# A change to a kernel

A Trainium2 kernel in raw Bass. Each change is traced through the code before it is run; then its result is given, and at the end why.

## The inputs

From the reference program:

~~~python
kernel_name = 'mk_decoder_postln_d1_seqx_r4_95dfd9'
~~~

The reference program's inputs, by name, type and shape:

~~~text
x: float32 [16, 256, 512]
ctx_2048: float32 [16, 256, 512]
L0_attn_Wq: float32 [512, 512]
L0_attn_Wk: float32 [512, 512]
L0_attn_Wv: float32 [512, 512]
L0_attn_Wo: float32 [512, 512]
L0_attn_bo: float32 [512]
L0_attn_lq1: float32 [16]
L0_attn_lq2: float32 [16]
L0_attn_lk1: float32 [16]
L0_attn_lk2: float32 [16]
L0_xattn_decay: float32 [1, 16, 1]
L0_ffn_W_fc: float32 [2048, 512]
L0_ffn_W_proj: float32 [512, 2048]
~~~

## The kernel

This version passes the check below. Parts that the changes do not touch are left out, as marked.

~~~python
from contextlib import ExitStack
import concourse.bass as bass
from concourse import mybir
import numpy as np
F32 = mybir.dt.float32
F32R = mybir.dt.float32r
BF16 = mybir.dt.bfloat16
I32 = mybir.dt.int32
ALU = mybir.AluOpType
ACT = mybir.ActivationFunctionType
AX = mybir.AxisListType.X
P = 128
B, S, D = 16, 256, 512
T = B * S
SB = 512
NSB = T // SB
TT = SB // P
KC = D // P
H = 16
HD = D // H
QD = HD // 2
LANES = P // H
G = SB // LANES
# ... lines 24 to 30 left out
QSCALE = float(QD) ** -0.5
# ... lines 32 to 36 left out
def at(i, per, k):
    return i * per + k
def later(i):
    return not (isinstance(i, int) and i == 0)
# ... lines 41 to 48 left out
def program(nc, x_in, ctx_in, wq, wk, wv, wo, bo, lq1, lq2, lk1, lk2, decay, w_fc, w_proj, out):
    x_t = x_in.rearrange("b s d -> (b s) d").rearrange("(i t p) d -> i p t d", i=NSB, p=P)
# ... lines 51 to 54 left out
    q_scr = nc.dram_tensor("q_scr", [NSB, LANES, D, G], F32, kind="Internal").ap()
    k_scr = nc.dram_tensor("k_scr", [NSB, LANES, D, G], F32, kind="Internal").ap()
    v_scr = nc.dram_tensor("v_scr", [NSB, LANES, D, G], F32, kind="Internal").ap()
    d_scr = nc.dram_tensor("d_scr", [P, H * G], F32, kind="Internal").ap()
    o_scr = nc.dram_tensor("o_scr", [NSB, LANES, D, G], F32, kind="Internal").ap()
# ... lines 60 to 62 left out
    with ExitStack() as stack:
        def sem(name):
            return stack.enter_context(nc.semaphore(name))
# ... lines 66 to 84 left out
        row_max = sb("s", "row_max", [P, 2, G // 2], F32)
        row_sum = sb("s", "row_sum", [P, 2, G // 2], F32)
        row_inv = sb("s", "row_inv", [P, 2, G // 2], F32)
        o_ms = sb("s", "o_ms", [P, G], F32)
        o_rs = sb("s", "o_rs", [P, G], F32)
        nt1 = sb("s", "nt1", [P, G], F32)
        nt2 = sb("s", "nt2", [P, G], F32)
# ... lines 92 to 112 left out
        qbd = sb("y", "qbd", [P, LANES, H, G], F32)
        dbd = sb("z", "dbd", [P, LANES, H, G], F32)
        k2 = sb("c", "k2", [P, 2 * H, G], F32)
        v2 = sb("c", "v2", [P, HD, G], F32)
        sc = sb("c", "sc", [P, 2, G // 2, 2 * H], F32)
        p1 = sb("c", "p1", [P, H, G], F32)
        p2 = sb("c", "p2", [P, H, G // 2], F32)
        diff = sb("c", "diff", [P, H, G], F32)
        o_sb = sb("c", "o_sb", [P, HD, G], F32)
        o_sq = sb("c", "o_sq", [P, 2, SB], F32)
# ... lines 123 to 131 left out
        xb = sb("x", "xb", [P, TT, D], F32)
# ... lines 133 to 148 left out
        ps_f = stack.enter_context(nc.psum_tensor("ps_f", [P, 2, 512], F32))
        ps_s = stack.enter_context(nc.psum_tensor("ps_s", [P, 4, 512], F32))
        ps_o = stack.enter_context(nc.psum_tensor("ps_o", [P, 512], F32))
        ps_t = stack.enter_context(nc.psum_tensor("ps_t", [P, 512], F32))
# ... lines 153 to 168 left out
        s_neg, s_y, s_max, s_cap = sem("s_neg"), sem("s_y"), sem("s_max"), sem("s_cap")
# ... lines 170 to 172 left out
        av_cp, av_sq = sem("av_cp"), sem("av_sq")
# ... lines 174 to 185 left out
        ot_ld, xb_ld, cx_ld = sem("ot_ld"), sem("xb_ld"), sem("cx_ld")
        ot_hi, ot_lo = sem("ot_hi"), sem("ot_lo")
        xb_bias = sem("xb_bias")
        cx_ps, cx_sq = sem("cx_ps"), sem("cx_sq")
        scanned = sem("scanned")
        rs_ps = sem("rs_ps")
        op_ps = sem("op_ps")
        y_done, y_st = sem("y_done"), sem("y_st")
# ... lines 194 to 196 left out
        x2_done = sem("x2_done")
        x2_cp = sem("x2_cp")
        xx_ps, xx_hi, xx_lo = sem("xx_ps"), sem("xx_hi"), sem("xx_lo")
# ... lines 200 to 215 left out
            return w[:, m, k, :] if m < 3 else wo_st[:, part, k, :]
        def rsqrt(step, y, x, t1, t2):
            step(nc.vector.tensor_scalar(y.bitcast(I32), x.bitcast(I32), -0.5, RSQRT_MAGIC, ALU.mult, ALU.add))
            for _ in range(3):
                step(nc.vector.tensor_tensor(t1, y, y, ALU.mult))
                step(nc.vector.scalar_tensor_tensor(out=t2, in0=t1, scalar=-0.5, in1=x, op0=ALU.mult, op1=ALU.mult))
                step(nc.vector.scalar_tensor_tensor(out=y, in0=t2, scalar=1.5, in1=y, op0=ALU.add, op1=ALU.mult))
        CUTS_2 = [0, 5, 10, 15, 20, 29, 33, 37, 42, 46, 51, 55, 60, 64]
        CUTS_1 = [0, 0, 0, 7, 13, 20, 26, 33, 39, 46, 52, 58, 64]
# ... lines 225 to 236 stand in the diff
            for i in range(3):
                body(i, i >= 2, i >= 1, False)
            with eng.Fori(3, NSB) as i:
                body(i, True, True, True)
        LAG = 3
        AT_CTX = [2, 3, 4, 5]
        AT_PROJ = [4, 5, 6, 7]
        AT_SCAN = [9, 10, 11, 12]
        def phase_b(eng, body):
# ... lines 246 to 251 left out
        def _(sp):
            for m, w in enumerate((wq, wk, wv, wo)):
                sp.dma_start(w_raw[:, m, :, :], w.rearrange("(c p) d -> p c d", p=P)).then_inc(wraw_ld[m], 16)
                if m == 1:
                    sp.dma_start(xa[:], x_t[0]).then_inc(xa_ld, 16)
            for n, l in enumerate((lq1, lk1, lq2, lk2)):
                sp.dma_start(lvec[:, n, :], l.rearrange("(a n) -> a n", a=1).to_broadcast([P, QD])).then_inc(lam_ld, 16)
            dec_v = decay.rearrange("a (k q) c -> q (a c) k", q=4)
            for q in range(4):
                sp.dma_start(dec[32 * q:32 * (q + 1), :], dec_v[q].to_broadcast([32, KC]),
                             allow_slow_non_contiguous=True).then_inc(dec_ld, 16)
            for part in range(2):
                sp.wait_ge(wtr_hi, 16)
                sp.wait_ge(wtr_lo, 16)
                sp.dma_start(wo_scr[part], wo_st[:, part, :, :].bitcast(F32)).then_inc(wo_wr, 16)
            def hold(*waits):
                for n, (signal, value) in enumerate(waits):
                    if n and not isinstance(value, int):
                        sp.sem_inc(passed, 1)
                    sp.wait_ge(signal, value)
            def f_written(i, chunks):
                return [(f_wr[n % 3], at(i, 64, 16 * (n // 3 + 1))) for n in chunks]
            def q_load(i, s):
                for t in range(LANES):
                    sp.dma_start(qbd[H * t:H * (t + 1), t, :, :],
                                 q_scr[i, t, s * 256:(s + 1) * 256, :].rearrange("(d a) g -> d a g", a=H)
                                 ).then_inc(qbd_ld, 16)
            def k2_load(i):
                sp.dma_start(k2[:], k_scr[i].rearrange("t (d h) g -> (t d) h g", h=2 * H)).then_inc(k2_ld, 16)
            def v2_load(i):
                hold(*([(av_ps, at(i, 4, 0))] if later(i) else []),
                     *f_written(i, (9, 10, 11)))
                sp.dma_start(v2[:], v_scr[i].rearrange("t (h e) g -> (t h) e g", e=HD)).then_inc(v2_ld, 16)
            def first_half_load(i):
                hold((s_ps, at(i, 4, 0)) if later(i) else (zeroed, 2), *f_written(i, (0, 1, 5, 6, 7)))
                k2_load(i)
                q_load(i, 0)
            def second_half_load(i):
                hold((s_ps, at(i, 4, 2)), *f_written(i, (2, 3)))
                q_load(i, 1)
            def diff_write(i):
                hold((s_diff, at(i, 2, 2)))
                sp.dma_start(d_scr, diff[:].rearrange("p h g -> p (h g)")).then_inc(d_wr, 16)
            def dbd_load(i):
                hold((d_wr, at(i, 16, 16)))
                for t in range(LANES):
                    sp.dma_start(dbd[H * t:H * (t + 1), t, :, :],
                                 d_scr[H * t:H * (t + 1), :].rearrange("a (h g) -> h a g", g=G)
                                 ).then_inc(dbd_ld, 16)
            def o_write(i):
                hold((o_done, i + 1))
                sp.dma_start(o_scr[i].rearrange("t (a e) g -> (t a) e g", e=HD), o_sb[:]).then_inc(o_wr, 16)
            def w2_write(i):
                for r in range(2):
                    hold((wt_ev, at(i, 4, r + 3)))
                    sp.dma_start(w2_scr[:, bass.ds(i * 2 + r, 1), :],
                                 w_st[:, r:r + 1, :]).then_inc(wt_wr[r], 16)
            def body(i, do_2, do_1, do_o, last=False):
                if do_2:
                    v2_load(i - 2)
                if not later(i):
                    sp.dma_start(w_in[:].rearrange("p (r d) -> p r d", d=D), fc_t[i]).then_inc(wt_ld, 16)
                if not last:
                    hold((xt_ps, at(i, 4, 4)))
                    sp.dma_start(xa[:], x_t[i + 1]).then_inc(xa_ld, 16)
                if do_1:
                    first_half_load(i - 1)
                if later(i):
                    hold((wt_ps, at(i, 4, 0)))
                    sp.dma_start(w_in[:].rearrange("p (r d) -> p r d", d=D), fc_t[i]).then_inc(wt_ld, 16)
# ... lines 322 to 329 left out
                hold((wt_ps, at(i, 4, 2)))
                sp.dma_start(w_in[:].rearrange("p (b n) -> p b n", b=4), proj_t[i]).then_inc(wt_ld, 16)
                for r in range(2):
                    hold((wt_ev, at(i, 4, r + 1)))
                    sp.dma_start(w1_scr[:, :, bass.ds(i * 256 + r * P, P)],
# ... lines 335 to 337 left out
            with sp.Fori(3, NSB - 1) as i:
                body(i, True, True, True)
            body(NSB - 1, True, True, True, last=True)
            def ot_load(i):
                for c in range(KC):
                    sp.dma_start(ot[:, c, :].rearrange("p (t g) -> p t g", g=G),
                                 o_scr[i, :, c * P:(c + 1) * P, :].rearrange("t p g -> p t g")).then_inc(ot_ld, 16)
            def load_first(i):
                sp.dma_start(cx[:], ctx_t[i]).then_inc(cx_ld, 16)
                ot_load(i)
            hold((f_ps, at(NSB, 12, 0)), (wo_wr, 32), (o_wr, 16))
            load_first(0)
            sp.dma_start(woh[:].bitcast(F32), wo_scr[0]).then_inc(wo_ld, 16)
            sp.dma_start(wol[:].bitcast(F32), wo_scr[1]).then_inc(wo_ld, 16)
            w2_write(NSB - 1)
            hold(*f_written(NSB - 1, (9, 10, 11)), *((w, at(NSB, 32, 0)) for w in wt_wr))
            sp.dma_start(bob[:], bo.rearrange("(a n) -> a n", a=1).to_broadcast([P, D])).then_inc(bo_ld, 16)
            sp.dma_start(xb[:], x_t[0]).then_inc(xb_ld, 16)
            v2_load(NSB - 2)
            o_write(NSB - 3)
            first_half_load(NSB - 1)
# ... lines 359 to 364 stand in the diff
            hold((s_ps, at(NSB, 4, 0)))
            for half in (slice(0, 2), slice(2, 4)):
# ... lines 367 to 376 stand in the diff
            o_write(NSB - 1)
            def body_b(i, prep, fin):
                if fin:
                    hold((o2_done, at(i, TT, 0)))
                    sp.dma_start(out_t[i - 1], res[:]).then_inc(out_wr, 16)
                if prep:
                    hold((ot_hi, i + 2), (ot_lo, i + 2), (cx_ps, at(i, TT, 2 * TT)))
                    load_first(i + 2)
                    hold((x2_done, at(i, TT, 2 * TT)))
                    sp.dma_start(xb[:], x_t[i + 2]).then_inc(xb_ld, 16)
            body_b(0, True, False)
            with sp.Fori(1, NSB - 2) as i:
# ... lines 389 to 391 left out
            hold((o2_done, at(NSB, TT, 0)))
            sp.dma_start(out_t[NSB - 1], res[:]).then_inc(out_wr, 16)
            sp.wait_ge(out_wr, 16 * NSB)
        @block.tensor
        def _(pe):
            pe.wait_ge(id_set, 2)
            for n in range(16):
# ... lines 399 to 403 left out
                for c in range(KC):
                    last = nc.tensor.transpose(ps_s[:, n % 4, c * P:(c + 1) * P],
                                               w_raw[:, n // 4, c, (n % 4) * P:(n % 4 + 1) * P], ident[:])
                last.then_inc(wtr_ps, 1)
            pe.wait_ge(wtr_hi, 16)
            pe.wait_ge(wtr_lo, 16)
            def x_transpose(i, t):
                if t == 0:
                    pe.wait_ge(xa_ld, at(i, 16, 16))
                    if later(i):
                        pe.wait_ge(wt_ev, at(i - 1, 4, 2))
                elif t == 1:
                    if later(i):
# ... lines 417 to 420 left out
                for k in range(KC):
                    last = nc.tensor.transpose(x_bank(t)[:, k * P:(k + 1) * P], xa[:, t, k * P:(k + 1) * P], ident[:])
                last.then_inc(xt_ps, 1)
            def project(i, n, beside):
                if n >= 2 or later(i):
# ... lines 426 to 430 left out
                for k in range(KC):
                    for w, xx in ((wh, xth), (wh, xtl), (wl, xth)):
                        last = nc.tensor.matmul(ps_f[:, n % 2, :], w[:, n // 4, k, cols], xx[:, k, :],
                                                start=(k == 0 and xx is xth and w is wh),
                                                stop=(k == KC - 1 and w is wl))
                    if k == KC - 1:
                        last.then_inc(f_ps, 1)
                    beside(k)
            def scores(i, c, first, end):
                if first == 0:
                    if c % 2 == 0:
                        pe.wait_ge(qbd_ld, at(i, 256, 128 * (c // 2 + 1)))
                    if c == 0:
# ... lines 444 to 451 stand in the diff
                for g in range(first, end):
                    gg = (c % 2) * (G // 2) + g
                    last = nc.tensor.matmul(bank[:, g, :], qbd[:, :, :, gg].rearrange("p a b -> p (a b)"),
                                            k2[:, :, gg], start=True, stop=True)
                if end == G // 2:
                    last.then_inc(s_ps, 1)
            def mix(i, c, first, end):
                if first == 0:
                    if c == 0:
                        pe.wait_ge(dbd_ld, at(i, 128, 128))
                        pe.wait_ge(v2_ld, at(i, 16, 16))
                        if isinstance(i, int) and i == NSB - 2:
# ... lines 464 to 479 stand in the diff
                    last.then_inc(av_ps, 1)
            def w_transpose(i, u, r):
                pe.wait_ge(wt_ev, at(i, 4, 2 * u + r))
                if r == 0:
                    tiles = TT if u == 0 or isinstance(i, int) and i == NSB - 1 else 2 * TT
                    pe.wait_ge(xt_hi, at(i, TT, tiles))
                    pe.wait_ge(xt_lo, at(i, TT, tiles))
                pe.wait_ge(wt_qs, at(i, 2, u + 1))
                for k in range(4):
# ... lines 489 to 492 left out
                    last = nc.tensor.transpose(ps_t[:, k * P:(k + 1) * P], src, ident[:])
                last.then_inc(wt_ps, 1)
            def woven_scores(i, half, first, end):
                for c in range(2):
                    a, b = max(first - 32 * c, 0), min(end - 32 * c, 32)
                    if a < b:
                        scores(i, 2 * half + c, a, b)
            def woven_mix(i, first, end):
                mix(i, first // 16, first % 16, (end - 1) % 16 + 1)
            def body(i, do_2, do_1, do_o):
# ... lines 503 to 508 left out
                for n in range(12):
                    def beside(k):
# ... lines 511 to 516 left out
                        if n >= 9 and do_2:
                            part = 4 * (n - 9) + k
                            woven_mix(i - 2, CUTS_M[part], CUTS_M[part + 1])
# ... lines 520 to 522 left out
                    if n in W_SECOND and later(i):
                        w_transpose(i - 1, 1, W_SECOND.index(n))
            phase_a(pe, body)
            def ctx_transpose(i, t):
                if t == 0:
                    pe.wait_ge(cx_ld, at(i, 16, 16))
                    if not later(i):
                        pe.wait_ge(wt_ev, at(NSB, 4, 0))
                    elif not (isinstance(i, int) and i == 1):
                        pe.wait_ge(m_step, at(i - 2, M_STEPS, 1))
                else:
                    pe.wait_ge(cx_sq, at(i, TT, t))
                for k in range(KC):
                    last = nc.tensor.transpose(ps_t[:, k * P:(k + 1) * P], cx[:, t, k * P:(k + 1) * P], ident[:])
                last.then_inc(cx_ps, 1)
            def out_project(i, t, beside=None):
# ... lines 539 to 549 stand in the diff
                    pe.wait_ge(y_done, 1)
                rows = slice(t * P, (t + 1) * P)
                for k in range(KC):
                    for a, w in ((oth, woh), (oth, wol), (otl, woh)):
                        last = nc.tensor.matmul(proj_bank(i, t), a[:, k, rows], w[:, k, :],
                                                start=(k == 0 and w is woh and a is oth),
                                                stop=(k == KC - 1 and a is otl))
                    if k == KC - 1:
                        last.then_inc(op_ps, 1)
                    if beside:
                        beside(k)
            def scan_transpose(i, t):
# ... lines 562 to 566 left out
                for k in range(KC):
                    last = nc.tensor.transpose(ps_t[:, k * P:(k + 1) * P], kv[:, k, t * P:(t + 1) * P], ident[:])
                last.then_inc(rs_ps, 1)
            def x2_transpose(i, t):
                bank = x2_bank(i, t)
                pe.wait_ge(x2_done, at(i, TT, TT))
                if t == 0:
                    pe.wait_ge(z_done, at(i, TT, TT))
                if t == 1:
                    pe.wait_ge(y_done, at(i, TT, TT))
                if t >= 2:
                    pe.wait_ge(xx_hi, at(i, TT, t - 1))
                    pe.wait_ge(xx_lo, at(i, TT, t - 1))
                for k in range(KC):
                    last = nc.tensor.transpose(bank[:, k * P:(k + 1) * P], x2n[:, t, k * P:(k + 1) * P], ident[:])
                last.then_inc(xx_ps, 1)
            def up(i, j):
                if j == 0:
                    if not later(i):
                        pe.wait_ge(w1_ld, 32)
                    pe.wait_ge(xx_hi, at(i, TT, TT))
                    pe.wait_ge(xx_lo, at(i, TT, TT))
                if j >= 2 or later(i):
                    pe.wait_ge(r_done, at(i, HC, j - 1))
                for k in range(KC):
                    for xx in (x2h, x2l):
                        last = nc.tensor.matmul(ps_f[:, j % 2, :], w1[:, k, j * P:(j + 1) * P], xx[:, k, :],
                                                start=(k == 0 and xx is x2h), stop=(k == KC - 1 and xx is x2l))
                last.then_inc(f1_ps, 1)
            def down(i, j):
                pe.wait_ge(hh_done, at(i, HC, j + 1))
                pe.wait_ge(hl_done, at(i, HC, j + 1))
                if j == 0 and later(i):
                    pe.wait_ge(f2_ev, at(i, TT, 0))
                if not later(i) and j % (HC // 2) == 0:
                    pe.wait_ge(w2_ld[j // (HC // 2)], 16)
                for t in range(TT):
                    for a in (hh, hl):
                        last = nc.tensor.matmul(ps_s[:, t, :], a[:, j % 4, t * P:(t + 1) * P], w2[:, j, :],
                                                start=(j == 0 and a is hh), stop=(j == HC - 1 and a is hl))
                last.then_inc(f2_ps, 1)
            def mean_square(i):
                if not later(i):
                    pe.wait_ge(const_ok, 1)
                pe.wait_ge(ha_done, at(i, HC - 1, HC - 1))
                if isinstance(i, int) and i == NSB - 1:
                    pe.wait_ge(m_step, at(i, M_STEPS, 0))
                for t in range(TT):
                    last = nc.tensor.matmul(ps_t[:, t:t + 1], h_acc[:, t * P:(t + 1) * P], ones[:],
                                            start=True, stop=True)
                last.then_inc(ms_ps, 1)
            for n in range(5):
                scores(NSB - 2, 2, 6 * n, 6 * n + (8 if n == 4 else 6))
# ... lines 620 to 623 left out
            for t in range(2):
                out_project(0, t, lambda k: scores(NSB - 2, 3, 16 * t + 4 * k, 16 * t + 4 * (k + 1)))
            ctx_transpose(0, 3)
            for t in range(2, TT):
                out_project(0, t)
            for c in (0, 1):
                scores(NSB - 1, c, 0, G // 2)
            mix(NSB - 2, 0, 0, G // 4)
            mix(NSB - 2, 1, 0, G // 4)
# ... lines 633 to 647 stand in the diff
                    if j == 0 and fin:
                        mean_square(i - 1)
                    if j >= LAG:
                        down(i, j - LAG)
# ... lines 652 to 658 stand in the diff
                for j in range(HC - LAG, HC):
                    if prep and j < HC - 1:
                        x2_transpose(i + 1, 2 * (j - HC + LAG))
                        x2_transpose(i + 1, 2 * (j - HC + LAG) + 1)
                    down(i, j)
            phase_b(pe, body_b)
            mean_square(NSB - 1)
        @block.scalar
        def _(act):
            for n in range(16):
                act.wait_ge(wtr_ps, n + 1)
                m, k = n // 4, n % 4
                for high, raw in zip(weight_columns(m, weight_part(m, k, wh, 0), True),
                                     weight_columns(m, ps_s[:, k, :], False)):
                    last = nc.scalar.activation(high, raw, ACT.Copy, scale=QSCALE if m == 0 else 1.0)
                last.then_inc(wtr_hi, 1)
            act.wait_ge(lam_step, 2)
            nc.scalar.activation(lexp[:], lsum[:], ACT.Exp).then_inc(lam_exp, 1)
            def x_upper(i, t):
                act.wait_ge(xt_ps, at(i, TT, t + 1))
                if t == 0 and later(i):
# ... lines 680 to 682 left out
            def f_copy(i, n):
                act.wait_ge(f_ps, at(i, 12, n + 1))
                if n >= 3 or later(i):
                    act.wait_ge(f_wr[n % 3], at(i, 64, 16 * (n // 3)))
                nc.scalar.activation(f_sb[:, n % 3, :], ps_f[:, n % 2, :], ACT.Copy).then_inc(f_ev, 1)
                act.wait_ge(f_ev, at(i, 12, n + 1))
                act.dma_start((q_scr, k_scr, v_scr)[n // 4][i, :, (n % 4) * P:(n % 4 + 1) * P, :]
                              .rearrange("t f g -> f t g"),
                              f_sb[:, n % 3, :].rearrange("p (t g) -> p t g", g=G)).then_inc(f_wr[n % 3], 16)
            def exps(i, c):
                act.wait_ge(s_sub, at(i, 4, c + 1))
                nc.scalar.activation(sc[:, c % 2, :, :], sc[:, c % 2, :, :], ACT.Exp).then_inc(s_exp, 1)
            def mixed(i, c):
# ... lines 696 to 706 stand in the diff
                    act.wait_ge(wt_pn, at(i, 2, 1))
                elif later(i):
                    act.wait_ge(wt_pn, at(i, 2, 0))
                nc.scalar.activation(w_b[:], w_in[:], ACT.Copy).then_inc(wt_b, 1)
            def w_copy(i, u, r):
                act.wait_ge(wt_ps, at(i, 4, 2 * u + r + 1))
                if u == 1 or later(i):
                    act.wait_ge(wt_wr[r], at(i, 32, 16 * u))
                nc.scalar.activation(w_st[:, r, :], ps_t[:], ACT.Copy).then_inc(wt_ev, 1)
            def body(i, do_2, do_1, do_o):
                for t in range(TT):
                    x_upper(i, t)
                if do_2:
                    exps(i - 2, 2)
                for n in range(12):
                    if do_2 and n >= 9:
                        mixed(i - 2, n - 9)
                    f_copy(i, n)
                    if do_2 and n == 2:
                        exps(i - 2, 3)
                    if n in W_FIRST:
                        w_copy(i, 0, W_FIRST.index(n))
                    if do_1 and n == 6:
                        exps(i - 1, 0)
# ... lines 731 to 734 left out
                    if do_1 and n == 8:
                        exps(i - 1, 1)
                    if n in W_SECOND and later(i):
                        w_copy(i - 1, 1, W_SECOND.index(n))
                if do_2:
                    mixed(i - 2, 3)
# ... lines 741 to 743 left out
            def out_upper(i):
                act.wait_ge(ot_ld, at(i, 64, 64))
                if later(i):
                    act.wait_ge(op_ps, at(i, TT, 0))
                nc.scalar.activation(oth[:], ot[:], ACT.Copy).then_inc(ot_hi, 1)
            def ctx_square(i, t):
                act.wait_ge(cx_ps, at(i, TT, t + 1))
                if t == 0 and later(i):
                    act.wait_ge(rs_ps, at(i, TT, 0))
                nc.scalar.activation(kv[:, :, t * P:(t + 1) * P], ps_t[:].rearrange("p (k t) -> p k t", k=KC),
                                     ACT.Square).then_inc(cx_sq, 1)
            def x2_upper(i, t):
                act.wait_ge(xx_ps, at(i, TT, t + 1))
                if t == 0 and later(i):
                    act.wait_ge(f1_ps, at(i, HC, 0))
                nc.scalar.activation(x2h[:, :, t * P:(t + 1) * P],
                                     x2_bank(i, t).rearrange("p (k t) -> p k t", k=KC),
                                     ACT.Copy).then_inc(xx_hi, 1)
            def hidden(i, j):
                act.wait_ge(f1_ps, at(i, HC, j + 1))
                if j >= 1 or later(i):
                    act.wait_ge(h_done, at(i, HC, j))
                nc.scalar.activation(r_sb[:], ps_f[:, j % 2, :], ACT.Relu).then_inc(r_done, 1)
                act.wait_ge(r_done, at(i, HC, j + 1))
                if j >= 4 or later(i):
                    act.wait_ge(hh_done, at(i, HC, j - 3))
                    act.wait_ge(hl_done, at(i, HC, j - 3))
                    act.wait_ge(hq_done, at(i, HC, j - 3))
                nc.scalar.activation(h_sb[:, j % 4, :], r_sb[:], ACT.Square).then_inc(h_done, 1)
                act.wait_ge(h_done, at(i, HC, j + 1))
# ... lines 774 to 782 stand in the diff
            exps(NSB - 1, 0)
# ... lines 784 to 804 stand in the diff
                    if j == 6:
                        act.wait_ge(x2_done, at(i, TT, TT))
                        if fin:
                            act.wait_ge(o1_done, at(i, TT, 0))
                        else:
                            act.wait_ge(o_wr, at(NSB, 16, 0))
                        nc.scalar.activation(x2c[:], x2n[:], ACT.Copy).then_inc(x2_cp, 1)
                if prep:
                    for t in range(TT):
# ... lines 814 to 817 left out
                for t in range(TT):
                    nc.scalar.activation(res[:, t, :], ps_s[:, t, :], ACT.Copy).then_inc(f2_ev, 1)
            phase_b(act, body_b)
        @block.vector
        def _(v):
            for n in range(16):
# ... lines 824 to 826 left out
                for low, high, raw in zip(weight_columns(m, weight_part(m, k, wl, 1), True),
                                          weight_columns(m, weight_part(m, k, wh, 0), True),
                                          weight_columns(m, ps_s[:, k, :], False)):
                    last = nc.vector.scalar_tensor_tensor(out=low, in0=raw, scalar=QSCALE if m == 0 else 1.0,
                                                          in1=high.bitcast(F32), op0=ALU.mult, op1=ALU.subtract)
                last.then_inc(wtr_lo, 1)
# ... lines 833 to 848 left out
            def soft_first(i, c):
                y = sc[:, c % 2, :, :]
                mx = row_max[:, c % 2, :]
                bank = ps_s[:, 2 * (c % 2):2 * (c % 2) + 2, :].rearrange("p b (g h) -> p (b g) h", h=2 * H)
                v.wait_ge(s_ps, at(i, 4, c + 1))
                nc.vector.tensor_scalar(y, bank, 0.0, -FMAX, ALU.min, ALU.max).then_inc(s_neg, 1)
                v.wait_ge(s_neg, at(i, 4, c + 1))
                nc.vector.scalar_tensor_tensor(out=y, in0=bank, scalar=0.0, in1=y, op0=ALU.max,
                                               op1=ALU.add).then_inc(s_y, 1)
                v.wait_ge(s_y, at(i, 4, c + 1))
                nc.vector.tensor_reduce(out=mx, in_=y, op=ALU.max, axis=AX).then_inc(s_max, 1)
                v.wait_ge(s_max, at(i, 4, c + 1))
                nc.vector.tensor_scalar(mx, mx, FMAX, None, ALU.min).then_inc(s_cap, 1)
                v.wait_ge(s_cap, at(i, 4, c + 1))
                nc.vector.scalar_tensor_tensor(out=y, in0=y, scalar=FMAX,
                                               in1=mx.unsqueeze(2).to_broadcast([P, G // 2, 2 * H]),
                                               op0=ALU.min, op1=ALU.subtract).then_inc(s_sub, 1)
            def soft_second(i, c):
                s, gh = c // 2, c % 2
                groups = slice(gh * (G // 2), (gh + 1) * (G // 2))
# ... lines 869 to 876 left out
                if s == 0:
                    nc.vector.tensor_tensor(p1[:, :, groups], kept, inv.unsqueeze(1).to_broadcast([P, H, G // 2]),
# ... lines 879 to 883 left out
                nc.vector.tensor_tensor(p2[:], kept, inv.unsqueeze(1).to_broadcast([P, H, G // 2]),
                                        ALU.mult).then_inc(s_p2, 1)
                v.wait_ge(s_p2, at(i, 2, gh + 1))
                if gh == 0 and later(i):
# ... lines 888 to 890 left out
            def square_sum(i, c):
                v.wait_ge(av_sq, at(i, 4, c + 1))
                nc.vector.tensor_reduce(out=o_ms[:, c * 16:(c + 1) * 16],
                                        in_=o_sq[:, c % 2, :].rearrange("p (g e) -> p g e", e=HD), op=ALU.add,
                                        axis=AX).then_inc(o_red, 1)
            def rms_scale(i):
# ... lines 897 to 902 left out
                step(nc.vector.tensor_scalar(o_ms[:], o_ms[:], 1.0 / HD, LN_EPS, ALU.mult, ALU.add))
# ... lines 904 to 906 left out
                v.wait_ge(av_cp, at(i, 4, 4))
                nc.vector.tensor_tensor(o_sb[:], o_sb[:], o_rs[:].unsqueeze(1).to_broadcast([P, HD, G]),
                                        ALU.mult).then_inc(o_done, 1)
            def w_signs(i, u):
# ... lines 911 to 920 left out
                elif later(i):
# ... lines 922 to 928 left out
            def body(i, do_2, do_1, do_o):
                for t in range(TT):
                    x_lower(i, t)
                if do_2:
                    soft_first(i - 2, 2)
                if do_o:
                    rms_scale(i - 3)
                if do_2:
                    soft_first(i - 2, 3)
# ... lines 938 to 940 left out
                if do_1:
                    soft_first(i - 1, 0)
                    soft_second(i - 1, 0)
                    soft_first(i - 1, 1)
                    soft_second(i - 1, 1)
                for c in range(4):
                    if do_2:
                        square_sum(i - 2, c)
# ... lines 949 to 951 left out
            def out_lower(i):
                v.wait_ge(ot_ld, at(i, 64, 64))
                v.wait_ge(ot_hi, i + 1)
                if later(i):
                    v.wait_ge(op_ps, at(i, TT, 0))
                nc.vector.tensor_tensor(otl[:], ot[:], oth[:].bitcast(F32), ALU.subtract).then_inc(ot_lo, 1)
            def add_projection(i, t):
                v.wait_ge(op_ps, at(i, TT, t + 1))
                v.wait_ge(xb_bias, at(i, TT, t + 1))
                nc.vector.tensor_tensor(xb[:, t, :], proj_bank(i, t), xb[:, t, :], ALU.add).then_inc(y_done, 1)
                v.wait_ge(y_done, at(i, TT, t + 1))
                nc.vector.bn_stats(stats[:, t, :], xb[:, t, :]).then_inc(y_st, 1)
# ... lines 964 to 992 left out
            def add_scan(i, t):
# ... lines 994 to 996 left out
                nc.vector.scalar_tensor_tensor(out=xb[:, t, :], in0=ps_t[:], scalar=1.0, in1=xb[:, t, :],
                                               op0=ALU.add, op1=ALU.mult).then_inc(z_done, 1)
                v.wait_ge(z_done, at(i, TT, t + 1))
                nc.vector.tensor_scalar(xb[:, t, :], xb[:, t, :], SCAN_CLAMP, -SCAN_CLAMP, ALU.min,
                                        ALU.max).then_inc(z_cap, 1)
                v.wait_ge(z_cap, at(i, TT, t + 1))
                nc.vector.bn_stats(stats[:, t, :], xb[:, t, :]).then_inc(z_st, 1)
            def x2_norm(i):
                if later(i):
                    v.wait_ge(x2_cp, i)
                norm(i, n_step, 2 * N_STEPS, N_STEPS, z_st, xb, x2n, x2_done, eps=LN_EPS * SCAN_SCALE ** 2,
                     var_max=SCAN_VAR_MAX)
            def x2_lower(i, t):
                v.wait_ge(xx_ps, at(i, TT, t + 1))
                v.wait_ge(xx_hi, at(i, TT, t + 1))
                cols = slice(t * P, (t + 1) * P)
                nc.vector.tensor_tensor(x2l[:, :, cols], x2_bank(i, t).rearrange("p (k t) -> p k t", k=KC),
                                        x2h[:, :, cols].bitcast(F32), ALU.subtract).then_inc(xx_lo, 1)
            def hidden_lower(i, j):
                v.wait_ge(hh_done, at(i, HC, j + 1))
                v.wait_ge(h_done, at(i, HC, j + 1))
                if j >= 4 or later(i):
# ... lines 1019 to 1041 left out
            def x1_norm(i):
                norm(i, n_step, 2 * N_STEPS, 0, y_st, xb, xb, x1_done, scale=SCAN_SCALE)
            v.wait_ge(dec_ld, 64)
            rms_scale(NSB - 3)
            out_lower(0)
            soft_first(NSB - 2, 2)
            add_projection(0, 0)
            soft_second(NSB - 2, 2)
            add_projection(0, 1)
            soft_first(NSB - 2, 3)
            soft_second(NSB - 2, 3)
            add_projection(0, 2)
            add_projection(0, 3)
            x1_norm(0)
            for c in (0, 1):
                soft_first(NSB - 1, c)
                soft_second(NSB - 1, c)
                scan(0, (2 * c, 2 * c + 1))
            square_sum(NSB - 2, 0)
# ... lines 1061 to 1080 stand in the diff
                    hidden_lower(i, j)
                    if fin:
                        if j == 0:
                            hidden_rms(i - 1)
                        if j in (1, 3):
                            add_hidden(i - 1, j - 1)
                            add_hidden(i - 1, j)
# ... lines 1088 to 1096 stand in the diff
                        if j == 8:
                            x1_norm(i + 1)
                        if j in AT_SCAN:
                            add_scan(i + 1, AT_SCAN.index(j))
                        if j == 12:
                            x2_norm(i + 1)
                if prep:
                    for t in range(TT):
                        x2_lower(i + 1, t)
# ... lines 1106 to 1111 left out
        def _(pool):
# ... lines 1113 to 1125 left out
                    nc.gpsimd.tensor_tensor(w_pos[:], w_pos[:], w_neg[:], ALU.subtract).then_inc(wt_q, 1)
                    pool.wait_ge(wt_q, at(i, 2, u + 1))
                    nc.gpsimd.tensor_tensor(w_in[:].rearrange("p (q w) -> p q w", w=WGROUP),
                                            w_pos[:].rearrange("p (q w) -> p q w", w=WGROUP),
                                            gscale[:].unsqueeze(2).to_broadcast([P, 2 * D // WGROUP, WGROUP]),
                                            ALU.mult).then_inc(wt_qs, 1)
            phase_a(pool, body)
            def add_bias(i, t):
                if t == 0:
# ... lines 1135 to 1145 stand in the diff
                    if j == 0:
                        if fin:
                            pool.wait_ge(ms_ps, i)
                        nc.gpsimd.tensor_tensor(h_acc[:], src, src, ALU.mult).then_inc(hq_done, 1)
                        pool.wait_ge(hq_done, at(i, HC, 1))
                        continue
                    if j >= 2:
                        pool.wait_ge(ha_done, at(i, HC - 1, j - 1))
                    nc.gpsimd.tensor_tensor(h_sq[:], src, src, ALU.mult).then_inc(hq_done, 1)
# ... lines 1155 to 1172 left out
~~~

## The check

Each version is built for the chip and then run in the instruction-level simulator with its race detector on. The run must end, and the outputs must be finite and agree with the reference within bounds. A version can fail by a data race, a semaphore race, a deadlock, NaN or inf, wrong values, a read of memory that it has not written, or a refusal by the build. The simulator fills memory that was never written with NaN and refuses most reads of bytes that still belong to an earlier tile.

## Change 1, to the kernel above

~~~diff
--- before.py
+++ after.py
@@ -225,12 +225,16 @@
         CUTS_M = [0, 5, 10, 16, 21, 26, 32, 37, 42, 48, 53, 58, 64]
         W_FIRST = (7, 8)
         W_SECOND = (1, 2)
-        def mix_bank(c):
-            return ps_s[:, 0, :] if c % 2 == 0 else ps_o[:]
+        def mix_bank(i, c):
+            if c % 2 == 0:
+                return ps_f[:, 0, :] if isinstance(i, int) and i == NSB - 2 else ps_s[:, 0, :]
+            return ps_o[:]
         def x_bank(t):
             return ps_t[:] if t % 2 == 0 else ps_f[:, 0, :]
         def proj_bank(i, t):
-            return (ps_f[:, 0, :], ps_f[:, 1, :], ps_o[:])[t % 3] if not later(i) else ps_o[:]
+            if isinstance(i, int) and i == 1:
+                return ps_f[:, t % 2, :]
+            return ps_o[:] if later(i) else (ps_f[:, 0, :], ps_f[:, 1, :], ps_o[:])[t % 3]
         def x2_bank(i, t):
             return ps_t[:] if t % 2 == 0 else ps_o[:] if later(i) else ps_f[:, 1, :]
         def phase_a(eng, body):
@@ -359,6 +363,10 @@
             diff_write(NSB - 2)
             dbd_load(NSB - 2)
             second_half_load(NSB - 1)
+            hold((ot_hi, 1), (ot_lo, 1), (op_ps, TT), (cx_ps, TT))
+            load_first(1)
+            hold((x2_done, TT))
+            sp.dma_start(xb[:], x_t[1]).then_inc(xb_ld, 16)
             diff_write(NSB - 1)
             v2_load(NSB - 1)
             dbd_load(NSB - 1)
@@ -367,10 +375,6 @@
                 sp.dma_start(w1[:, half, :].bitcast(F32), w1_scr[:, half, :]).then_inc(w1_ld, 16)
                 if half.start == 0:
                     o_write(NSB - 2)
-            hold((ot_hi, 1), (ot_lo, 1), (cx_ps, TT))
-            load_first(1)
-            hold((x2_done, TT))
-            sp.dma_start(xb[:], x_t[1]).then_inc(xb_ld, 16)
             hold((av_ps, at(NSB, 4, 0)))
             for half in (slice(0, HC // 2), slice(HC // 2, HC)):
                 sp.dma_start(w2[:, half, :].bitcast(F32), w2_scr[:, half, :]).then_inc(w2_ld[half.start > 0], 16)
@@ -444,8 +448,8 @@
                         pe.wait_ge(k2_ld, at(i, 16, 16))
                     if c >= 2 or later(i):
                         pe.wait_ge(s_y, at(i, 4, c - 1))
+                    before = 0 if isinstance(i, int) and i == NSB - 1 else 3
                     if c == 2 and later(i):
-                        before = 1 if isinstance(i, int) and i == NSB - 1 else 3
                         pe.wait_ge(av_cp, at(i - 1, 4, before))
                         pe.wait_ge(av_sq, at(i - 1, 4, before))
                 bank = ps_s[:, 2 * (c % 2):2 * (c % 2) + 2, :].rearrange("p b (g h) -> p (b g) h", h=2 * H)
@@ -464,16 +468,14 @@
                             pe.wait_ge(y_done, TT)
                         if isinstance(i, int) and i == NSB - 1:
                             pe.wait_ge(s_y, at(NSB, 4, -1))
-                        else:
+                        elif not (isinstance(i, int) and i == NSB - 2):
                             pe.wait_ge(s_y, at(i + 1, 4, 1))
-                    if c == 2 and isinstance(i, int) and i == NSB - 2:
-                        pe.wait_ge(s_y, at(NSB, 4, -1))
                     if c >= 2 or later(i):
                         pe.wait_ge(av_cp, at(i, 4, c - 1))
                         pe.wait_ge(av_sq, at(i, 4, c - 1))
                 for g in range(first, end):
                     gg = c * (G // 4) + g
-                    last = nc.tensor.matmul(mix_bank(c)[:, g * HD:(g + 1) * HD],
+                    last = nc.tensor.matmul(mix_bank(i, c)[:, g * HD:(g + 1) * HD],
                                             dbd[:, :, :, gg].rearrange("p a b -> p (a b)"), v2[:, :, gg],
                                             start=True, stop=True)
                 if end == G // 4:
@@ -539,11 +541,18 @@
                 if t == 0:
                     pe.wait_ge(ot_hi, i + 1)
                     pe.wait_ge(ot_lo, i + 1)
+                    if isinstance(i, int) and i == 1:
+                        pe.wait_ge(av_cp, at(NSB - 1, 4, -1))
+                        pe.wait_ge(av_sq, at(NSB - 1, 4, -1))
+                        pe.wait_ge(xx_hi, TT)
+                        pe.wait_ge(xx_lo, TT)
                     if not later(i):
                         pe.wait_ge(wo_ld, 32)
                         pe.wait_ge(f_ev, at(NSB, 12, 0))
                         pe.wait_ge(av_cp, at(NSB - 2, 4, 0))
                         pe.wait_ge(av_sq, at(NSB - 2, 4, 0))
+                elif isinstance(i, int) and i == 1:
+                    pe.wait_ge(y_done, at(i, TT, t - 1))
                 elif later(i):
                     pe.wait_ge(y_done, at(i, TT, t))
                 elif t == 3:
@@ -633,15 +642,16 @@
             for t in range(TT):
                 scan_transpose(0, t)
                 scores(NSB - 1, 2, 8 * t, 8 * (t + 1))
-            scores(NSB - 1, 3, 0, G // 2)
+            mix(NSB - 2, 2, 0, G // 4)
             x2_transpose(0, 0)
             x2_transpose(0, 1)
-            for c in (2, 3):
-                mix(NSB - 2, c, 0, G // 4)
+            scores(NSB - 1, 3, 0, G // 2)
             x2_transpose(0, 2)
             x2_transpose(0, 3)
-            for c in range(4):
-                mix(NSB - 1, c, 0, G // 4)
+            mix(NSB - 2, 3, 0, G // 4)
+            out_project(1, 0)
+            for t in range(1, TT):
+                out_project(1, t, lambda k: woven_mix(NSB - 1, CUTS_M[4 * t - 4 + k], CUTS_M[4 * t - 3 + k]))
             def body_b(i, prep, fin):
                 for j in range(HC):
                     up(i, j)
@@ -652,7 +662,7 @@
                     if prep:
                         if j in AT_CTX:
                             ctx_transpose(i + 1, AT_CTX.index(j))
-                        if j in AT_PROJ:
+                        if j in AT_PROJ and later(i):
                             out_project(i + 1, AT_PROJ.index(j))
                         if j in AT_SCAN:
                             scan_transpose(i + 1, AT_SCAN.index(j))
@@ -696,11 +706,11 @@
                 act.wait_ge(av_ps, at(i, 4, c + 1))
                 if c == 0 and later(i):
                     act.wait_ge(o_wr, at(i, 16, 0))
-                nc.scalar.activation(o_sb[:, :, c * 16:(c + 1) * 16], mix_bank(c).rearrange("p (g e) -> p e g", e=HD),
+                nc.scalar.activation(o_sb[:, :, c * 16:(c + 1) * 16], mix_bank(i, c).rearrange("p (g e) -> p e g", e=HD),
                                      ACT.Copy).then_inc(av_cp, 1)
                 if c >= 2:
                     act.wait_ge(o_red, at(i, 4, c - 1))
-                nc.scalar.activation(o_sq[:, c % 2, :], mix_bank(c), ACT.Square).then_inc(av_sq, 1)
+                nc.scalar.activation(o_sq[:, c % 2, :], mix_bank(i, c), ACT.Square).then_inc(av_sq, 1)
             def w_round(i, u):
                 act.wait_ge(wt_ld, at(i, 32, 16 * (u + 1)))
                 if u == 1:
@@ -774,9 +784,10 @@
                 if j >= 4 or later(i):
                     act.wait_ge(f2_ps, at(i, HC, j - 3))
                 nc.scalar.activation(hh[:, j % 4, :], h_sb[:, j % 4, :], ACT.Copy).then_inc(hh_done, 1)
-            for t in range(3):
-                ctx_square(0, t)
+            ctx_square(0, 0)
             out_upper(0)
+            ctx_square(0, 1)
+            ctx_square(0, 2)
             exps(NSB - 2, 2)
             ctx_square(0, 3)
             exps(NSB - 2, 3)
@@ -784,21 +795,22 @@
             exps(NSB - 1, 1)
             mixed(NSB - 2, 0)
             mixed(NSB - 2, 1)
+            out_upper(1)
             exps(NSB - 1, 2)
-            exps(NSB - 1, 3)
+            mixed(NSB - 2, 2)
             x2_upper(0, 0)
             x2_upper(0, 1)
-            mixed(NSB - 2, 2)
-            mixed(NSB - 2, 3)
+            exps(NSB - 1, 3)
             x2_upper(0, 2)
             x2_upper(0, 3)
+            mixed(NSB - 2, 3)
             for c in range(4):
                 mixed(NSB - 1, c)
             def body_b(i, prep, fin):
                 for j in range(HC):
                     hidden(i, j)
                     if prep:
-                        if j == 1:
+                        if j == 1 and later(i):
                             out_upper(i + 1)
                         if j in AT_CTX:
                             ctx_square(i + 1, AT_CTX.index(j))
@@ -1061,20 +1073,22 @@
             square_sum(NSB - 2, 1)
             for t in range(TT):
                 add_scan(0, t)
+            soft_first(NSB - 1, 2)
             x2_norm(0)
-            soft_first(NSB - 1, 2)
+            x2_lower(0, 0)
+            x2_lower(0, 1)
+            out_lower(1)
             soft_first(NSB - 1, 3)
             soft_second(NSB - 1, 2)
             soft_second(NSB - 1, 3)
-            x2_lower(0, 0)
-            x2_lower(0, 1)
+            x2_lower(0, 2)
+            x2_lower(0, 3)
             square_sum(NSB - 2, 2)
             square_sum(NSB - 2, 3)
             rms_scale(NSB - 2)
-            x2_lower(0, 2)
-            x2_lower(0, 3)
-            for c in range(4):
-                square_sum(NSB - 1, c)
+            for t in range(TT):
+                add_projection(1, t)
+                square_sum(NSB - 1, t)
             rms_scale(NSB - 1)
             def body_b(i, prep, fin):
                 for j in range(HC):
@@ -1088,9 +1102,9 @@
                         if j == 4:
                             out_norm(i - 1)
                     if prep:
-                        if j == 2:
+                        if j == 2 and later(i):
                             out_lower(i + 1)
-                        if j in AT_PROJ:
+                        if j in AT_PROJ and later(i):
                             add_projection(i + 1, AT_PROJ.index(j))
                         if j in (6, 7):
                             scan(i + 1, range(2 * j - 12, 2 * j - 10))
@@ -1135,11 +1149,12 @@
                     pool.wait_ge(xb_ld, at(i, 16, 16))
                 nc.gpsimd.tensor_tensor(xb[:, t, :], xb[:, t, :], bob[:], ALU.add).then_inc(xb_bias, 1)
             pool.wait_ge(bo_ld, 16)
-            for t in range(TT):
-                add_bias(0, t)
+            for i in range(2):
+                for t in range(TT):
+                    add_bias(i, t)
             def body_b(i, prep, fin):
                 for j in range(HC):
-                    if j < TT and prep:
+                    if j < TT and prep and later(i):
                         add_bias(i + 1, j)
                     pool.wait_ge(h_done, at(i, HC, j + 1))
                     src = h_sb[:, j % 4, :]
~~~

### Trace

1. The hunks, in order.
 - `mix_bank(i, c)`: even chunks of block NSB-2 = 6 move from `ps_s[:,0]` to `ps_f[:,0]`.
 - `proj_bank`: block 1 uses `ps_f[:, t % 2]` in place of `ps_o`.
 - SP: `load_first(1)` and the `xb` load for block 1 move ahead of `diff_write(7)`, with `(op_ps, TT)` added.
 - `scores`: `before` becomes 0 for block 7.
 - `mix`: the `s_y` waits of block 6 go.
 - `out_project`: new waits for i == 1.
 - PE tail: mix(6,2) and mix(6,3) are reordered, and `out_project(1, t)` is hoisted with mix(7) woven in. `body_b` skips projection 1.
 - ACT: `mixed` takes the new bank; `out_upper(1)` is hoisted and the order of `x2_upper`, `exps` and `mixed` changes.
 - DVE: `out_lower(1)` and `add_projection(1, t)` are hoisted and the tail is reordered.
 - Pool: `add_bias(1, t)` is hoisted.

2. Constants: NSB = 8, TT = 4, KC = 4, G/4 = 16. PE order in the tail is scores(7,0), scores(7,1), mix(6,0), mix(6,1), scan_transpose(0,t) with scores(7,2), mix(6,2), x2_transpose(0,0..1), scores(7,3), x2_transpose(0,2..3), mix(6,3), out_project(1,0), then out_project(1,1..3) with mix(7), then `up(0,0)`.

3. Does mix(6,0) overwrite a live `ps_f[:,0]`? Projection block 0 left t = 0 and t = 3 there. The kept line `pe.wait_ge(y_done, TT)` requires all four `add_projection(0, t)` reads. The bank is free. mix(6,2) needs `av_cp`/`av_sq` >= 25, which is mixed(6,0), the previous reader of that bank. Closed.

4. Is `before = 0` enough for scores(7,2)? It writes `ps_s` banks 0 and 1. mix(6) no longer uses `ps_s`, so only the mixes of block 5 matter, and `av_cp >= 24` covers them. The earlier scores(7,0) is covered by `s_y >= 29`. The removal of `s_y` in mix(6) is matched by the bank move. mix(7,0) returns to `ps_s[:,0]` and waits `s_y >= at(8,4,-1) = 31`, the last pass of soft_first(7,2) that reads the bank. Closed.

5. Does the new order deadlock? SP stops at `hold((ot_hi,1),(ot_lo,1),(op_ps,4),(cx_ps,4))`. All of these come from work before mix(6). It then needs `x2_done >= 4`. DVE reaches `x2_norm(0)` after soft_first(7,2), which needs `s_ps >= 31`, from scores(7,2). That needs the second `qbd` half, issued by SP before this hold. ACT's `out_upper(1)` needs `ot_ld >= 128`, issued by SP before its `x2_done` hold, so exps(7,2) follows. No cycle.

6. The rest of the chain: mix(6,2) needs 25; x2_transpose(0,2) needs `xx_hi`/`xx_lo` >= 1. DVE does `x2_lower(0,0)` right after `x2_norm(0)`, and ACT does `x2_upper(0,0)` after mixed(6,2). soft_first(7,3) needs `s_ps >= 32`, issued after x2_transpose(0,1). mixed(6,3) needs `o_red >= 26+1-1 = 26`, from square_sum(6,1), which DVE passed earlier (`at(6,4,2)` = 26). mix(7,0) needs `dbd_ld` of block 7, after `v2_load(7)` held on `av_ps >= 28`, which mix(6,3) gives. mixed(7,0) needs `o_wr >= 112`, given by `o_write(6)` after `rms_scale(6)`, which comes before `add_projection(1,0)`. It ends as far as the printed lines show.

7. Operands of projection 1. `oth` is rewritten after `op_ps >= 4`; `otl` by `out_lower(1)` after `ot_hi >= 2`, with the same `op_ps` wait. `xb` is reloaded after `x2_done >= 4`, and Pool's bias waits `xb_ld >= 32`. `add_projection(1,t)` waits `xb_bias >= 5 + t`. Each byte has a writer before its read.

8. Is `ps_f` free at out_project(1,0)? `av_cp`, `av_sq` >= `at(7,4,-1) = 27` means mixed(6,2) has read bank 0. `xx_hi`, `xx_lo` >= 4 means x2 bank `ps_f[:,1]` has been read. t = 1 waits `y_done >= 4`, harmless. t = 2 waits `y_done >= 5`, so bank 0 is read by add_projection(1,0). t = 3 waits `y_done >= 6`, so bank 1 is read by add_projection(1,1). Within the projection all is ordered.

9. Who protects the last two results? Projection (1,2) lies in `ps_f[:,0]`, read by DVE at `tensor_tensor(xb[:, t, :], proj_bank(i, t), xb[:, t, :], ...)`, raising `y_done` to 7. Projection (1,3) lies in `ps_f[:,1]`, raising it to 8. The next writers are `up(0,0)` and `up(0,1)`, into `ps_f[:, j % 2, :]`. The waits printed in `up` for i = 0, j = 0 are `w1_ld >= 32`, `xx_hi >= 4`, `xx_lo >= 4`. For j = 1 there are none, since `if j >= 2 or later(i)` is false. No `y_done` appears.

10. Can one of those waits imply `y_done >= 8` indirectly? `xx_hi` and `xx_lo` at 4 were already required by out_project(1,0). `w1_ld` comes from SP after `hold((s_ps, 32))` and, between its halves, `o_write(6)`, which needs `o_done >= 7`. `rms_scale(6)` gives that, and on DVE it stands ahead of add_projection(1,0). So `w1_ld` says nothing about later DVE work.

11. Does the woven mix imply it? The slices run 0..21, 21..42 and 42..64 for t = 1, 2, 3. mix(7,3) starts at 48, inside t = 3, and waits `av_cp`/`av_sq` >= 30, which is mixed(7,0) and mixed(7,1) on ACT. Neither has a DVE wait later than `o_wr`, which depends on `rms_scale(6)`. Chunk 2 waits 29. The PE therefore learns at most `y_done >= 6` from out_project(1,3).

12. DVE's side: order is add(1,0), square_sum(7,0), add(1,1), square_sum(7,1), add(1,2), square_sum(7,2), add(1,3). The last waits `op_ps >= 8` and sits behind square_sum(7,2), which needs mixed(7,2). After the last projection matmul the PE goes straight to `up(0,0)`, and then to `up(0,1)` in the bank add(1,3) reads. Nothing orders either pair. Per the Trainium skill's PSUM page, TensorE writing a bank × quadrant that VectorE reads at the same time is a `PSUM_COLLISION`, and the hardware does not arbitrate.

13. Was there cover before? Projection 1 used `ps_o`, which `up` never touches, so the missing wait came with the new bank choice. Remaining place: `down(0,0)` writes `ps_s`, ordered after mixed(7,c) through ACT's in-order `hh_done`. Closed.

14. Forecast: no deadlock is visible, operands are legal, and all moved reads have writers. The first fault is a PSUM race: `up(0,0)` against add_projection(1,2) on `ps_f[:,0]`, and `up(0,1)` against add_projection(1,3) on `ps_f[:,1]`. Timing might hide the first pair, but the ordering is absent on every schedule, so the race detector should report it.

Verdict before the run: it fails with a data race (chance of passing: 8 in 100).

### Result

The version failed with a data race.

~~~text
PsumBankConflict: PSUM bank conflict (core 0): PE WRITE(ps_f) and the earlier DVE READ(ps_f) both use PSUM bank 0, partitions 0-31, and nothing orders them: the earlier instruction is DVE instruction #630 and engine PE is only synchronized with DVE instructions through #627.
Prior Instruction I-6064 : DVE TensorTensor wait:S[xb_bias]>=7 out=[dt.float32@xb_101_set+1024:[[2048, 128], [1, 512]]] in=[dt.float32@ps_f_set:[[1024, 128], [1, 512]], dt.float32@xb_101_set+1024:[[2048, 128], [1, 512]]] op=AluOpType.add  update:S[y_done]++1
Current Instruction I-2746 :  PE Matmult wait:S[xx_lo]>=4 out=[dt.float32@ps_f_set:[[1024, 128], [1, 512]]] in=[dt.float32r@x2h_105_set:[[2048, 128], [1, 512]], dt.float32r@w1_107_set:[[8192, 128], [1, 128]]] start_tensor_calc=True stop_tensor_calc=False tile_size=(128, 128) tile_position=(0, 0) 
~~~

## Trying a fix

Steps 9 to 12 found it. DVE #630 (`xb_bias` >= 7) is `add_projection(1, 2)` reading `ps_f[:, 0]`; the PE matmul is `up(0, 0)`, synchronized only through DVE #627. `up` must wait `y_done` >= 7, then 8 for its second bank.

~~~diff
--- before.py
+++ after.py
@@ -598,4 +598,6 @@
                 if j >= 2 or later(i):
                     pe.wait_ge(r_done, at(i, HC, j - 1))
+                else:
+                    pe.wait_ge(y_done, at(1, TT, 3 + j))
                 for k in range(KC):
                     for xx in (x2h, x2l):
~~~

The new branch runs only for `up(0, 0)` and `up(0, 1)`, waiting for 7 and 8, the counts of the last DVE reads of the two banks. All mixes and the projections of blocks 0 and 1 precede them on the PE, so DVE can reach both counts and no cycle appears. Later `y_done` increments follow the counted ones. The remaining risk is a hazard of the hoisted work in left-out lines or shared SBUF space that the first race hid. Chance of passing: 84 in 100.

The patched version passed the check.

The run confirms that the two waits leave no fault that the check reports; the patched version was not run on a chip. The patch cures the race and asks for no more than each bank needs: `up(0, 0)` may still overlap `add_projection(1, 3)`. It keeps the whole change and gives up only the unordered overlap. No hoisted hunk was tested alone.

## Why change 1 failed

The rule is that TensorE and VectorE may not touch one PSUM bank × quadrant together, and that hardware does not arbitrate. It comes from the Trainium skill's PSUM page. Before the change, projection 1 used `ps_o[:]`, which `up` never writes, so `up` needed no wait on its adds. A chip on which the accesses overlap raises `PSUM_COLLISION`, and a write that lands before the read replaces unread sums; whether its timing brings either is not known.

The trace in hindsight. Steps 9 to 12 decided it, and the message confirms the first of the two pairs.

Step 12 is false where it says "After the last projection matmul the PE goes straight to `up(0,0)`": `beside(3)` still issues mix(7) groups 58 to 63, in chunk 3. They add no wait of their own, and chunk 3's waits reach only `av_cp`/`av_sq` 30, so the gap stands.

Step 6's absence of deadlock rested partly on left-out lines. The patched version passing settles that doubt for the simulator, and steps 3, 4 and 7 with it. The second pair, in steps 12 and 14, was never named by a message; the patched version orders it by its own wait at j = 1.

To carry over. When a result moves into PSUM banks that another phase reuses, list the reader of the last use of each bank and find a wait, direct or through another engine, that orders that phase's first write to the same bank after it. In a rotation over two banks, the waits made for reuse inside it leave the last use of each bank uncovered.
